# Expert phase: gathered token rows are transposed by DMA on the sync queue instead of by TensorE and ScalarE

A Trainium2 kernel in raw Bass, reviewed for correctness before it was run.

## The reference

~~~python
import numpy as np
import jax
import jax.numpy as jnp
def _softmax(x, axis=-1):
    return jax.nn.softmax(x, axis=axis)
def _gelu(x):
    return jax.nn.gelu(x, approximate=True)
def _silu(x):
    return jax.nn.silu(x)
def _sigmoid(x):
    return jax.nn.sigmoid(x)
def _layernorm(x, axis=-1, eps=1e-05):
    m = jnp.mean(x, axis=axis, keepdims=True)
    v = jnp.var(x, axis=axis, keepdims=True)
    return (x - m) / jnp.sqrt(v + eps)
def _scatter_add(tgt, idx, src, axis=0):
    return tgt.at[idx].add(src)
def _segment_sum(src, seg, n):
    return jax.ops.segment_sum(src, seg, n)
kernel_name = 'mk_adaln_d1_jaxref_r4_538580'
def setup_inputs(seed: int=0):
    np.random.seed(seed)
    _w = jnp.asarray
    def _L0_attn_setup():
        import jax, jax.numpy as jnp
        import numpy as np
        D_MODEL = 256
        N_HEADS = 16
        WINDOW = 64
        S_DIM = 128
        BATCH = 1
        SEQ = 1024
        EPS = 1e-05
        def _layernorm(x, g, b):
            mu = jnp.mean(x, -1, keepdims=True)
            var = jnp.mean((x - mu) ** 2, -1, keepdims=True)
            return (x - mu) * jax.lax.rsqrt(var + EPS) * g + b
        def _windowed_attn(xn, W_qkv, W_O, b_O):
            Bq, T, d = xn.shape
            H, Dh, C = (N_HEADS, d // N_HEADS, WINDOW)
            N = T // C
            qkv = xn @ W_qkv
            q, k, v = jnp.split(qkv, 3, axis=-1)
            def blk(t):
                return t.reshape(Bq, T, H, Dh).transpose(0, 2, 1, 3).reshape(Bq, H, N, C, Dh)
            Qb, Kb, Vb = (blk(q), blk(k), blk(v))
            def win(t):
                prev = jnp.concatenate([jnp.zeros_like(t[:, :, :1]), t[:, :, :-1]], axis=2)
                return jnp.concatenate([prev, t], axis=3)
            Kw, Vw = (win(Kb), win(Vb))
            scores = jnp.einsum('bhncd,bhnkd->bhnck', Qb, Kw) / np.sqrt(Dh).astype(np.float32)
            qi = jnp.arange(C)[:, None]
            kk = jnp.arange(2 * C)[None, :]
            band = (kk > qi) & (kk <= qi + C)
            mask = jnp.where((jnp.arange(N) == 0)[:, None, None], band & (kk >= C), band)
            scores = jnp.where(mask[None, None], scores, -jnp.inf)
            p = jax.nn.softmax(scores, axis=-1)
            o = jnp.einsum('bhnck,bhnkd->bhncd', p, Vw)
            o = o.reshape(Bq, H, T, Dh).transpose(0, 2, 1, 3).reshape(Bq, T, d)
            return o @ W_O + b_O
        key = jax.random.key(seed)
        ks = jax.random.split(key, 10)
        d, s = (D_MODEL, S_DIM)
        def w(k, shape, fan_in):
            return jax.random.normal(k, shape, jnp.float32) * fan_in ** (-0.5)
        return {'x': jax.random.normal(ks[0], (BATCH, SEQ, d), jnp.float32), 'ln1_g': jnp.ones((d,), jnp.float32), 'ln1_b': jnp.zeros((d,), jnp.float32), 'ln2_g': jnp.ones((d,), jnp.float32), 'ln2_b': jnp.zeros((d,), jnp.float32), 'W_qkv': w(ks[1], (d, 3 * d), d), 'W_O': w(ks[2], (d, d), d), 'b_O': jnp.zeros((d,), jnp.float32), 'W_ug': w(ks[3], (d, s + d), d), 'b_ug': jnp.zeros((s + d,), jnp.float32), 'B_w': w(ks[4], (d, s), d), 'A': jax.random.uniform(ks[5], (s,), jnp.float32, -0.1, 0.1), 'C_w': w(ks[6], (s, d), s), 'mlp_W1': w(ks[7], (d, 4 * d), d), 'mlp_b1': jnp.zeros((4 * d,), jnp.float32), 'mlp_W2': w(ks[8], (4 * d, d), 4 * d), 'mlp_b2': jnp.zeros((d,), jnp.float32)}
    _L0_attn_in = _L0_attn_setup()
    def _L0_ffn_setup():
        import jax, jax.numpy as jnp
        import numpy as np
        ALPHA = 1.702
        LIMIT = 9.0
        TOP_K = 2
        def swiglu(x):
            g, v = (x[..., 0::2], x[..., 1::2])
            g = jnp.clip(g, None, LIMIT)
            v = jnp.clip(v, -LIMIT, LIMIT)
            return g * jax.nn.sigmoid(ALPHA * g) * (v + 1)
        key = jax.random.key(seed)
        ks = jax.random.split(key, 6)
        B, L, D = (2, 512, 256)
        E, F = (8, 512)
        s_gate = 1.0 / np.sqrt(D)
        s1 = 1.0 / np.sqrt(D)
        s2 = 1.0 / np.sqrt(F)
        return {'x': jax.random.normal(ks[0], (B, L, D), dtype=jnp.float32), 'gate_w': jax.random.normal(ks[1], (D, E), dtype=jnp.float32) * s_gate, 'dense_1_w': jax.random.normal(ks[2], (E, 2 * F, D), dtype=jnp.float32) * s1, 'dense_1_b': jnp.zeros((E, 2 * F), dtype=jnp.float32), 'dense_2_w': jax.random.normal(ks[3], (E, D, F), dtype=jnp.float32) * s2, 'dense_2_b': jnp.zeros((E, D), dtype=jnp.float32)}
    _L0_ffn_in = _L0_ffn_setup()
    _L0_c = _w((lambda *s: np.random.randn(*s).astype(np.float32) * 0.05)(16, 256))
    _L0_wmod = _w((lambda *s: np.random.randn(*s).astype(np.float32) * 0.05)(256, 6 * 256) * 256 ** (-0.5))
    _d = {'L0_attn_x': _L0_attn_in['x'], 'L0_attn_ln1_g': _L0_attn_in['ln1_g'], 'L0_attn_ln1_b': _L0_attn_in['ln1_b'], 'L0_attn_ln2_g': _L0_attn_in['ln2_g'], 'L0_attn_ln2_b': _L0_attn_in['ln2_b'], 'L0_attn_W_qkv': _L0_attn_in['W_qkv'], 'L0_attn_W_O': _L0_attn_in['W_O'], 'L0_attn_b_O': _L0_attn_in['b_O'], 'L0_attn_W_ug': _L0_attn_in['W_ug'], 'L0_attn_b_ug': _L0_attn_in['b_ug'], 'L0_attn_B_w': _L0_attn_in['B_w'], 'L0_attn_A': _L0_attn_in['A'], 'L0_attn_C_w': _L0_attn_in['C_w'], 'L0_attn_mlp_W1': _L0_attn_in['mlp_W1'], 'L0_attn_mlp_b1': _L0_attn_in['mlp_b1'], 'L0_attn_mlp_W2': _L0_attn_in['mlp_W2'], 'L0_attn_mlp_b2': _L0_attn_in['mlp_b2'], 'L0_ffn_gate_w': _L0_ffn_in['gate_w'], 'L0_ffn_dense_1_w': _L0_ffn_in['dense_1_w'], 'L0_ffn_dense_1_b': _L0_ffn_in['dense_1_b'], 'L0_ffn_dense_2_w': _L0_ffn_in['dense_2_w'], 'L0_ffn_dense_2_b': _L0_ffn_in['dense_2_b'], 'L0_c': _L0_c, 'L0_wmod': _L0_wmod}
    _x0 = _d['L0_attn_x']
    _d['L0_attn_x'] = jax.random.normal(jax.random.fold_in(jax.random.key(seed), 1), (16, 512, 256), dtype=_x0.dtype)
    del _x0
    return _d
def reference(L0_attn_x, L0_attn_ln1_g, L0_attn_ln1_b, L0_attn_ln2_g, L0_attn_ln2_b, L0_attn_W_qkv, L0_attn_W_O, L0_attn_b_O, L0_attn_W_ug, L0_attn_b_ug, L0_attn_B_w, L0_attn_A, L0_attn_C_w, L0_attn_mlp_W1, L0_attn_mlp_b1, L0_attn_mlp_W2, L0_attn_mlp_b2, L0_ffn_gate_w, L0_ffn_dense_1_w, L0_ffn_dense_1_b, L0_ffn_dense_2_w, L0_ffn_dense_2_b, L0_c, L0_wmod):
    def _L0_attn_ref(x, ln1_g, ln1_b, ln2_g, ln2_b, W_qkv, W_O, b_O, W_ug, b_ug, B_w, A, C_w, mlp_W1, mlp_b1, mlp_W2, mlp_b2):
        import jax, jax.numpy as jnp
        import numpy as np
        D_MODEL = 256
        N_HEADS = 16
        WINDOW = 64
        S_DIM = 128
        BATCH = 1
        SEQ = 1024
        EPS = 1e-05
        def _layernorm(x, g, b):
            mu = jnp.mean(x, -1, keepdims=True)
            var = jnp.mean((x - mu) ** 2, -1, keepdims=True)
            return (x - mu) * jax.lax.rsqrt(var + EPS) * g + b
        def _windowed_attn(xn, W_qkv, W_O, b_O):
            Bq, T, d = xn.shape
            H, Dh, C = (N_HEADS, d // N_HEADS, WINDOW)
            N = T // C
            qkv = xn @ W_qkv
            q, k, v = jnp.split(qkv, 3, axis=-1)
            def blk(t):
                return t.reshape(Bq, T, H, Dh).transpose(0, 2, 1, 3).reshape(Bq, H, N, C, Dh)
            Qb, Kb, Vb = (blk(q), blk(k), blk(v))
            def win(t):
                prev = jnp.concatenate([jnp.zeros_like(t[:, :, :1]), t[:, :, :-1]], axis=2)
                return jnp.concatenate([prev, t], axis=3)
            Kw, Vw = (win(Kb), win(Vb))
            scores = jnp.einsum('bhncd,bhnkd->bhnck', Qb, Kw) / np.sqrt(Dh).astype(np.float32)
            qi = jnp.arange(C)[:, None]
            kk = jnp.arange(2 * C)[None, :]
            band = (kk > qi) & (kk <= qi + C)
            mask = jnp.where((jnp.arange(N) == 0)[:, None, None], band & (kk >= C), band)
            scores = jnp.where(mask[None, None], scores, -jnp.inf)
            p = jax.nn.softmax(scores, axis=-1)
            o = jnp.einsum('bhnck,bhnkd->bhncd', p, Vw)
            o = o.reshape(Bq, H, T, Dh).transpose(0, 2, 1, 3).reshape(Bq, T, d)
            return o @ W_O + b_O
        xn = _layernorm(x, ln1_g, ln1_b)
        attn = _windowed_attn(xn, W_qkv, W_O, b_O)
        ug = xn @ W_ug + b_ug
        u = ug[..., :S_DIM]
        g = jax.nn.sigmoid(ug[..., S_DIM:])
        drive = xn @ B_w + u
        def step(s, ut):
            s2 = A * s + ut
            return (s2, s2)
        s0 = jnp.zeros((x.shape[0], S_DIM), x.dtype)
        _, states = jax.lax.scan(step, s0, drive.transpose(1, 0, 2))
        y_ssm = jnp.einsum('tbs,sd->btd', states, C_w)
        x = x + g * attn + (1.0 - g) * y_ssm
        h = _layernorm(x, ln2_g, ln2_b)
        x = x + jax.nn.gelu(h @ mlp_W1 + mlp_b1, approximate=False) @ mlp_W2 + mlp_b2
        return x
    def _L0_ffn_ref(x, gate_w, dense_1_w, dense_1_b, dense_2_w, dense_2_b):
        import jax, jax.numpy as jnp
        import numpy as np
        ALPHA = 1.702
        LIMIT = 9.0
        TOP_K = 2
        def swiglu(x):
            g, v = (x[..., 0::2], x[..., 1::2])
            g = jnp.clip(g, None, LIMIT)
            v = jnp.clip(v, -LIMIT, LIMIT)
            return g * jax.nn.sigmoid(ALPHA * g) * (v + 1)
        B, L, D = x.shape
        xf = x.reshape(B * L, D)
        gate = xf @ gate_w
        weights, sel = jax.lax.top_k(gate, k=TOP_K)
        weights = jax.nn.softmax(weights, axis=-1)
        h = jnp.einsum('ecd,td->tec', dense_1_w, xf) + dense_1_b[None]
        h = swiglu(h)
        y = jnp.einsum('edf,tef->ted', dense_2_w, h) + dense_2_b[None]
        y_sel = jnp.take_along_axis(y, sel[:, :, None], axis=1)
        out = jnp.einsum('tkd,tk->td', y_sel, weights)
        return out.reshape(B, L, D)
    x = L0_attn_x
    mod = (_silu(L0_c) @ L0_wmod).reshape(L0_c.shape[0], 6, 1, -1)
    sa, ca, ga, sb, cb, gb = (mod[:, 0], mod[:, 1], mod[:, 2], mod[:, 3], mod[:, 4], mod[:, 5])
    ga = (2 * (ga >= 0) - 1) * jnp.maximum(jnp.abs(ga), 0.25)
    gb = (2 * (gb >= 0) - 1) * jnp.maximum(jnp.abs(gb), 0.25)
    h = _layernorm(x, axis=-1) * (1 + ca) + sa
    x = x + ga * _L0_attn_ref(h, L0_attn_ln1_g, L0_attn_ln1_b, L0_attn_ln2_g, L0_attn_ln2_b, L0_attn_W_qkv, L0_attn_W_O, L0_attn_b_O, L0_attn_W_ug, L0_attn_b_ug, L0_attn_B_w, L0_attn_A, L0_attn_C_w, L0_attn_mlp_W1, L0_attn_mlp_b1, L0_attn_mlp_W2, L0_attn_mlp_b2)
    h = _layernorm(x, axis=-1) * (1 + cb) + sb
    x = x + gb * _L0_ffn_ref(h, L0_ffn_gate_w, L0_ffn_dense_1_w, L0_ffn_dense_1_b, L0_ffn_dense_2_w, L0_ffn_dense_2_b)
    return x
_drawn_inputs = setup_inputs
def setup_inputs(seed=0):
    import zlib
    import numpy as np
    out = dict(_drawn_inputs(seed))
    spreads = {'L0_attn_ln1_g': (1.0, 0.2),
     'L0_attn_ln1_b': (0.0, 0.1),
     'L0_attn_ln2_g': (1.0, 0.2),
     'L0_attn_ln2_b': (0.0, 0.358),
     'L0_attn_b_O': (0.0, 0.39),
     'L0_attn_b_ug': (0.0, 0.339),
     'L0_attn_mlp_b1': (0.0, 0.375),
     'L0_attn_mlp_b2': (0.0, 0.1),
     'L0_ffn_dense_1_b': (0.0, 0.395),
     'L0_ffn_dense_2_b': (0.0, 0.47)}
    factors = {'L0_attn_A': 2.945}
    for name, (base, spread) in spreads.items():
        noise = np.random.default_rng([zlib.crc32(name.encode()), seed]).standard_normal(out[name].shape)
        drawn = base * np.exp(spread * noise) if base else spread * noise
        out[name] = jnp.asarray(drawn.astype(out[name].dtype))
    for name, factor in factors.items():
        out[name] = (out[name] * factor).astype(out[name].dtype)
    return out
~~~

## The kernel before

This version passed the check below.

Parts that the change does not touch are left out, as marked.

~~~python
import math
from contextlib import ExitStack
import concourse.bass as bass
from concourse import mybir
ALU = mybir.AluOpType
ACT = mybir.ActivationFunctionType
AX = mybir.AxisListType
F32 = mybir.dt.float32
F16 = mybir.dt.float16
BF16 = mybir.dt.bfloat16
I32 = mybir.dt.int32
U32 = mybir.dt.uint32
P = 128
D = 256
KD = D // P
L = 512
TT = L // P
WIN = 64
NW = L // WIN
H = 16
DH = D // H
PAIRS = H // 2
S = 128
FM = 4 * D
FMC = FM // P
E = 8
F = 512
FC = F // P
EPS = 1e-5
MASKED = -1e30
SCALE = DH ** -0.5
SEED, NEWTON, SHIFT = 3, 12, 2
ROOT = 13
PIECE = 2 * F + FC // 2 * D
ROWS = 256
SENDS = 4
BLANK = 3 * ROWS
# ... lines 38 to 42 left out
class Memory:
    def __init__(self, nc, ctx, phase):
        self.nc, self.ctx, self.phase = nc, ctx, phase
    def sb(self, name, shape, dt=F32):
        return self.ctx.enter_context(self.nc.sbuf_tensor(self.phase + name, shape, dt))
    def ps(self, name, shape, dt=F32):
        return self.ctx.enter_context(self.nc.psum_tensor(self.phase + name, shape, dt))
    def counter(self, name, per=1):
        return Counter(self.ctx.enter_context(self.nc.semaphore(self.phase + name)), per)
def wait_alone(eng, sem, value, passed):
    eng.wait_ge(sem, value).then_inc(passed.sem, 1)
def seed_inverse_root(dve, sig, i, n, var, v, y):
    dve.tensor_scalar(v, var, EPS, None, ALU.add).then_inc(sig.sem, 1)
# ... lines 56 to 58 left out
    dve.tensor_scalar(y.bitcast(I32), y.bitcast(I32), -1.0, float(0x5F3759DF), ALU.mult, ALU.add
                      ).then_inc(sig.sem, 1)
def refine_inverse_root(pool, sig, i, n, v, y, a, passed):
    for _ in range(3):
        for op in (lambda: pool.tensor_tensor(a, y, y, ALU.mult),
# ... lines 64 to 67 left out
            n += 1
            wait_alone(pool, sig.sem, sig.at(i, n), passed)
def inverse_root(dve, sig, i, var, v, y, a):
    n = 0
# ... lines 72 to 87 left out
class Startup:
    def __init__(self, nc, ctx, din, w, scratch, out, n_rows, banks):
# ... lines 90 to 109 left out
        self.blank = m.sb("blank", [P, BLANK, 2])
        self.zeros = m.sb("zeros", [P, ROWS // P, 2 * D])
        self.brow = m.sb("brow", [1, 3, D])
        self.parts = m.sb("parts", [1, 3, 3, D], BF16)
# ... lines 114 to 169 left out
    def store_blanks(self, sp):
# ... lines 171 to 174 left out
        for dst, width in ((xs, 2 * D), (out, D)):
            sp.dma_start(dst[self.n_rows:self.n_rows + ROWS, :].rearrange("(r p) d -> p r d", p=P),
                         self.zeros[:, :, 0:width]).then_inc(self.blank_out.sem, 16)
    def tanh(self, act):
        act.wait_ge(self.c_in.sem, 16)
        act.activation(self.th[:], self.cT[:], ACT.Tanh, scale=0.5).then_inc(self.c_made.sem, 1)
    def high_part(self, act, j):
# ... lines 182 to 184 left out
        else:
            self.arrived(act, j)
        act.copy(dst[0][:], self.stage[j][:]).then_inc(self.high.sem, 1)
    def low_part(self, eng, j, done):
        dst = self.jobs[j][0]
# ... lines 190 to 242 left out
    def negate(self, dve):
        dve.wait_ge(self.low.sem, 6)
        for part in range(2):
            dve.tensor_scalar(self.w["nc"][part][:], self.w["c"][part][:], -1.0, None, ALU.mult
                              ).then_inc(self.shaped.sem, 1)
    def split_rows(self, pool):
# ... lines 249 to 256 left out
    def constants(self, pool):
# ... lines 258 to 264 left out
        step(pool.affine_select(out=self.w["identf"][:], in_=self.w["identf"][:], compare_op=ALU.is_equal, fill=0.0,
                                base=0, pattern=[[-1, P]], channel_multiplier=1))
        for name in ("identb", "identh"):
            step(pool.tensor_copy(self.w[name][:], self.w["identf"][:]))
        pool.sem_inc(self.made.sem, 1)
# ... lines 270 to 310 left out
    def blanks(self, pool):
        pool.memset(self.zeros[:], 0.0).then_inc(self.blanked.sem, 1)
        pool.memset(self.blank[:], 0.0).then_inc(self.blanked.sem, 1)
        pool.wait_ge(self.blanked.sem, 2)
        pool.iota(self.blank[:, :, 0:1].bitcast(I32), pattern=[[0, BLANK // ROWS], [1, ROWS]], base=self.n_rows,
                  channel_multiplier=0).then_inc(self.blanked.sem, 1)
def mixer(nc, din, w, keep, scratch, out, NB):
    with ExitStack() as ctx:
# ... lines 319 to 330 left out
        xTf = m.sb("xTf", [P, KD, L])
        Qh = m.sb("Qh", [P, 2, NW, 2, WIN], F16)
        Ql = m.sb("Ql", [P, 2, NW, 2, WIN], F16)
        xTh, xTl, V, mx = (w[n] for n in ("xTh", "xTl", "V", "mx"))
        Kt = m.sb("Kt", [P, 2, 2, L], F16)
        Kz = w["Kz"]
        drv = m.sb("drv", [P, L])
        st = m.sb("st", [P, L])
        sth = m.sb("sth", [P, L], F16)
        stl = m.sb("stl", [P, L], F16)
        prob = m.sb("prob", [P, 2, PAIRS * P])
        rden = m.sb("rden", [P, 2, KD, WIN])
        on = m.sb("on", [P, 2, KD, WIN])
        oTh = m.sb("oTh", [P, 2, L], F16)
        oTl = m.sb("oTl", [P, 2, L], F16)
        mix = m.sb("mix", [P, TT, D])
        sc = m.ps("sc", [P, 4, 512])
        pj = m.ps("pj", [P, 2, 512])
        pv = m.ps("pv", [P, 512])
        pm = m.ps("pm", [P, 512])
        maxT = pm[:, 0:P // 2].bitcast(BF16)
        x_bank = k_bank = [sc[:, 0, :], sc[:, 1, :]]
# ... lines 353 to 410 left out
        NORMS = {2: (5, 6), 3: (7,), NW: (8,)}
# ... lines 412 to 419 left out
        def _(sp):
# ... lines 421 to 432 left out
            def body(b, more):
# ... lines 434 to 448 left out
                gate = scratch["mod"][bass.ds(b, 1), 5 * D:6 * D].to_broadcast([P, D])
                for n, (part, t) in enumerate((("gate", 0), ("gate", 1), ("x", 0), ("gate", 2), ("x", 1), ("gate", 3),
                                               ("x", 2), ("x", 3))):
                    if more and n == 0:
                        sp.wait_ge(s_h.sem, s_h.at(b, 4))
                    else:
                        sp.wait_ge(maxed.sem, maxed.at(b, n + 1))
                    if part == "gate":
                        sp.dma_start(scratch["xs"][bass.ds(b * L + t * P, P), D:2 * D], gate
                                     ).then_inc(gate_out.sem, 16)
# ... lines 459 to 466 left out
                sp.dma_start(scratch["x1"][bass.ds(b, 1), :, :].rearrange("a (t p) d -> p (a t) d", p=P),
                             x1[:]).then_inc(x1_out.sem, 16)
            for part in (slice(0, P // 2), slice(P // 2, P)):
                sp.dma_start(x[part, 0, :], din["x"][0, part, :]).then_inc(x_in.sem, 16)
            for t in range(1, TT):
                load_tile(0, t)
# ... lines 473 to 671 left out
        def _(act):
            def affine(b):
# ... lines 674 to 679 left out
                for k in range(KD):
                    act.wait_ge(xT_f.sem, xT_f.at(b, k + 1))
                    act.copy(xTh[:, k, WIN:], xTf[:, k, :]).then_inc(xT_hi.sem, 1)
            def normalize_x1(b, tiles):
                done = (NB, NEWTON) if isinstance(b, int) and b == NB - 2 else (b + 2, 2 * NEWTON)
# ... lines 685 to 689 left out
            def high_keys(b):
                for c in range(2):
                    act.wait_ge(k_mm.sem, k_mm.at(b, c + 1))
                    act.copy(Kt[:, 0, c, :], k_bank[c]).then_inc(k_hi.sem, 1)
            def open_gates(b, u):
                act.wait_ge(gate_mm.sem, gate_mm.at(b, u + 1))
# ... lines 696 to 699 left out
            def body(b, last):
# ... lines 701 to 710 left out
                for u in range(4):
                    act.wait_ge(v_mm.sem, v_mm.at(b, u + 1))
                    blocks = V[:, 2 * u:2 * u + 2].rearrange("p n i a (c d) -> p (n i) (a c) d", c=2)
                    act.copy(blocks[:, :, 0:4:3, :],
                             v_bank[u].rearrange("p (m a d) -> p m a d", m=2 * PAIRS, a=2)
                             ).then_inc(v_sb.sem, 1)
                for s in steps:
# ... lines 718 to 722 left out
                    if s == 1:
                        act.wait_ge(scanned.sem, scanned.at(b, 1))
                        act.copy(sth[:], st[:]).then_inc(st_hi.sem, 1)
                    if s < 2:
                        open_gates(b, s)
                    if 0 <= s - 3 < NW:
                        n = s - 3
                        act.wait_ge(o_norm.sem, o_norm.at(b, n + 1))
                        act.copy(oTh[:, :, WIN * n:WIN * n + WIN], on[:, n % 2, :, :]).then_inc(oT_hi.sem, 1)
                    if s in (6, 7) and not (isinstance(b, int) and b == 0):
                        normalize_x1(b - 1, (2 * s - 12, 2 * s - 11))
# ... lines 734 to 772 left out
        def normalize(dve, b, src, half, done):
            dve.wait_ge(s_rstd.sem, s_rstd.at(b, NEWTON + half * (NEWTON + SHIFT)))
            for t in range(TT):
                dve.tensor_scalar(nrm[:, t, :], src[:, t, :], mv[:, t, 0:1], rs[:, t:t + 1], ALU.subtract,
                                  ALU.mult).then_inc(done.sem, 1)
        def layer_norms(dve, b, part):
            if part == 0:
                dve.wait_ge(x_in.sem, x_in.at(b, 16 * TT + 16))
                moments(dve, b, x, range(TT))
            if part == 1:
                aggregate(dve, b, 0)
            if part == 2:
                dve.wait_ge(xT_mm.sem, xT_mm.at(b, 0))
                normalize(dve, b, x, 0, s_norm0)
            if part == 5:
                dve.wait_ge(s_h.sem, s_h.at(b, 2))
                moments(dve, b, h, (0, 1))
            if part == 6:
                moments(dve, b, h, (2, 3))
            if part == 7:
                aggregate(dve, b, 1)
            if part == 8:
                normalize(dve, b, h, 1, s_norm1)
        @block.vector
        def _(dve):
# ... lines 798 to 817 left out
            def body(b, last):
# ... lines 819 to 834 left out
                for s in steps:
# ... lines 836 to 854 left out
                    if not last:
                        for part in NORMS.get(s, ()):
                            layer_norms(dve, b + 1, part)
                    elif s == 3:
                        aggregate(dve, NB, 1)
# ... lines 860 to 973 left out
ROUTE = 20
GATE_TOP = 9.0 / (1.0 + math.exp(-1.702 * 9.0))
HB = 4
POOLED = (0, 1, 2, 3)
def mlp(nc, din, w, x_w, scratch, out, NB, keep, capacity):
    assert NB <= 2 * E
    with ExitStack() as ctx:
# ... lines 981 to 989 left out
        xTf = m.sb("xTf", [P, KD, L])
        xT = [m.sb(n, [P, KD, L], F16) for n in ("xTh", "xTl")]
        hid = m.sb("hid", [P, HB, L])
        hd = [m.sb(n, [P, FMC, L], F16) for n in ("hidh", "hidl")]
        stage = m.sb("stage", [P, PIECE])
        piece = expert_pieces(din, x_w, stage)
        x2 = m.sb("x2", [P, TT, D])
        h2 = m.sb("h2", [P, TT, D])
        rows = m.sb("rows", [P, TT, 2, D], F16)
        entry = m.sb("entry", [P, SENDS, TT, 2, 2])
        gap = m.sb("gap", [P, TT])
        ids = m.sb("ids", [P, TT])
        hT = m.sb("hT", [P, TT, 4, P], F16)
        lg = m.sb("lg", [P, TT, E])
        srt = m.sb("srt", [P, TT, 8])
# ... lines 1005 to 1013 left out
        tiles = Plan(nc, ctx, keep, capacity, n_tiles(NB))
        pj = m.ps("pj", [P, 2, 512])
        po = m.ps("po", [P, 2, 512])
        pt = m.ps("pt", [P, 2, 1024], F16)
        pg = m.ps("pg", [P, 512])
        pp = m.ps("pp", [P, 512])
        base = keep["base"]
        n1_in, n1_out, x1_out = keep["n1_in"], keep["n1_out"], keep["x1_out"]
# ... lines 1022 to 1100 left out
        def _(pe):
# ... lines 1102 to 1110 left out
            def hidden(b, c):
# ... lines 1112 to 1115 left out
                for k in range(KD):
                    last = hi_lo_products(pe, pj[:, c % 2, :], [a[:, k, c * P:(c + 1) * P] for a in w["w1"]],
                                          [a[:, k, :] for a in xT], k == 0, k == KD - 1)
                last.then_inc(hid_mm.sem, 1)
            def project(b, t):
# ... lines 1121 to 1128 left out
            def transpose_rows(a):
                pe.wait_ge(row_lo.sem, row_lo.at(a, 1))
                for u in range(2):
                    for t in (2 * u, 2 * u + 1):
                        for i in range(2):
                            for k in range(KD):
                                at = ((t % 2) * 4 + i * 2 + k) * P
                                last = pe.transpose(pt[:, u, at:at + P], rows[:, t, i, k * P:(k + 1) * P],
                                                    w["identh"][:])
                    last.then_inc(hT_mm.sem, 1)
            def gate(a):
# ... lines 1140 to 1178 left out
        def _(act):
            def copy_rows(a):
                for u in range(2):
                    act.wait_ge(hT_mm.sem, hT_mm.at(a, u + 1))
                    act.copy(hT[:, 2 * u:2 * u + 2, :, :].rearrange("p t i q -> p (t i q)"), pt[:, u, :]
                             ).then_inc(hT_sb.sem, 1)
            def x_parts(b):
# ... lines 1186 to 1189 left out
                for k in range(KD):
                    act.wait_ge(xT_f.sem, xT_f.at(b, k + 1))
                    act.copy(xT[0][:, k, :], xTf[:, k, :]).then_inc(xT_hi.sem, 1)
            def weigh(a):
                act.wait_ge(route.sem, route.at(a, 13))
# ... lines 1195 to 1202 left out
            def body(b, behind, last):
                if behind >= 3:
                    weigh(b - 3)
                for c in range(FMC + 1):
# ... lines 1207 to 1215 left out
                    if c > 0:
                        act.wait_ge(hid_f.sem, hid_f.at(b, c))
                        act.copy(hd[0][:, c - 1, :], hid[:, (c - 1) % HB, :]).then_inc(hid_hi.sem, 1)
                if not last:
                    x_parts(b + 1)
                if behind >= 2:
                    copy_rows(b - 2)
                act.wait_ge(piece_in.sem, piece_in.at(b, 32))
                for _, area, places in piece(b):
                    act.copy(places[0], area).then_inc(piece_hi.sem, 1)
            x_parts(0)
            loop(act, body)
            weigh(NB - 3)
            store_rows(NB - 2)
            copy_rows(NB - 2)
            store_x2(NB - 1)
            weigh(NB - 2)
            store_rows(NB - 1)
            copy_rows(NB - 1)
            weigh(NB - 1)
            act.wait_ge(x2_out.sem, 16 * NB)
            act.wait_ge(row_out.sem, 16 * NB)
        @block.vector
        def _(dve):
# ... lines 1240 to 1247 left out
            def moments_x2(a):
                for t in range(TT):
                    dve.wait_ge(x2_sb.sem, x2_sb.at(a, t + 1))
                    dve.bn_stats(stats[:, t, :], x2[:, t, :]).then_inc(t_stats.sem, 1)
            def deviations(passed):
                wait_alone(dve, t_stats.sem, t_stats.at(passed, 4), dve_passed)
                for t in range(TT):
                    dve.bn_aggr(mv[:, t, :], stats[:, t, :]).then_inc(t_aggr.sem, 1)
                dve.wait_ge(t_aggr.sem, t_aggr.at(passed, 4))
                inverse_root(dve, root, passed, mv[:, :, 1], ve[:], rs[:], nt[:])
            def scale_x2(a):
                dve.wait_ge(sh_in.sem, sh_in.at(a, 16))
# ... lines 1260 to 1323 left out
            def low_x(b):
                for k in range(KD):
                    dve.wait_ge(xT_hi.sem, xT_hi.at(b, k + 1))
                    dve.tensor_tensor(xT[1][:, k, :], xTf[:, k, :], xT[0][:, k, :], ALU.subtract
                                      ).then_inc(xT_lo.sem, 1)
            def add_x1(b, t):
# ... lines 1330 to 1420 left out
class Plan:
# ... lines 1422 to 1438 left out
    def make(self, dve):
# ... lines 1440 to 1445 left out
        for n, ins in enumerate((
            lambda: dve.tensor_tensor(cnt[:], base[:], self.start[:], ALU.subtract),
            lambda: dve.tensor_scalar(cnti[:], cnt[:], float(ROWS - 1), None, ALU.add),
            lambda: dve.tensor_scalar(cnti[:], cnti[:], ROWS.bit_length() - 1, None, ALU.logical_shift_right),
            lambda: dve.tensor_copy(whole[:], cnti[:]),
            lambda: dve.tensor_tensor_scan(cum[:], ones[:], whole[:], 0.0, ALU.mult, ALU.add),
# ... lines 1452 to 1456 left out
            lambda: dve.tensor_tensor(first[:], tile[:], before[:], ALU.subtract),
            lambda: dve.tensor_scalar(first[:], first[:], float(ROWS), None, ALU.mult),
            lambda: dve.scalar_tensor_tensor(out=first[:], in0=ex[:], scalar=float(self.capacity), in1=first[:],
                                             op0=ALU.mult, op1=ALU.add),
# ... lines 1461 to 1469 left out
    w2 = din["x_w2"].rearrange("e (h f p) d -> (e h) p f d", p=P, f=half)
    stage1, stage2 = stage[:, 0:2 * F], stage[:, 2 * F:].rearrange("p (f d) -> p f d", f=half)
    def piece(j):
        return ((w1[bass.ds(j, 1), :, :].rearrange("a p n -> (a p) n"), stage1,
                 [a[:, bass.ds(j, 1), :].rearrange("p a n -> p (a n)") for a in x["w1"]]),
                (w2[bass.ds(j, 1), :, :, :].rearrange("a p f d -> (a p) f d"), stage2,
                 [a[:, bass.ds(j, 1), :, :].rearrange("p a f d -> p (a f) d") for a in x["w2"]]))
    return piece
def expert_weights(nc, din, x, first):
    with ExitStack() as inner:
        m = Memory(nc, inner, "xload_")
        stage = m.sb("stage", [P, PIECE])
        piece = expert_pieces(din, x, stage)
        jobs = [part for j in range(first, 2 * E) for part in piece(j)]
        loaded, split, split_hi = (m.counter(n) for n in ("loaded", "split", "split_hi"))
        block = inner.enter_context(nc.Block(no_gpsimd_drain=True))
        @block.sync
        def _(sp):
            for n, (src, area, _) in enumerate(jobs):
                sp.wait_ge(split.sem, max(n - 1, 0))
                sp.dma_start(area, src).then_inc(loaded.sem, 16)
                sp.wait_ge(loaded.sem, 16 * (n + 1))
        @block.scalar
        def _(act):
            for n, (_, area, places) in enumerate(jobs):
                act.wait_ge(loaded.sem, 16 * (n + 1))
                act.copy(places[0], area).then_inc(split_hi.sem, 1)
        @block.vector
        def _(dve):
            for n, (_, area, places) in enumerate(jobs):
                dve.wait_ge(split_hi.sem, n + 1)
                dve.tensor_tensor(places[1], area, places[0], ALU.subtract).then_inc(split.sem, 1)
def experts(nc, w, x, keep, scratch, out, capacity, n_tiles):
    RT = ROWS // P
    SLOTS = 6
    LEAD = 3
    last_row = E * capacity
    groups = n_tiles // SLOTS
    assert n_tiles % SLOTS == 0 and groups > 2
    with ExitStack() as ctx:
        m = Memory(nc, ctx, "experts_")
        entry = m.sb("entry", [P, SLOTS, RT, 2])
        rows = m.sb("rows", [P, SLOTS, RT, 2 * D])
        tokens = rows[:].bitcast(F16)
        xT = m.sb("xT", [P, 2, 2, KD, ROWS], F16)
        g = m.sb("g", [P, 2, 2 * ROWS])
        v = m.sb("v", [P, 2, 2 * ROWS])
        hf = m.sb("hf", [P, 2, 2 * ROWS])
        h = [m.sb(n, [P, 2, FC, ROWS], F16) for n in ("hh", "hl")]
        y = m.sb("y", [P, 2, RT, D])
        pt = m.ps("pt", [P, 2 * KD, ROWS], F16)
        pg = m.ps("pg", [P, 2, 512])
        pv = m.ps("pv", [P, 2, 512])
        py = m.ps("py", [P, 2, 512])
        entry_in = [m.counter(f"entry_in{s}", 16) for s in range(SLOTS)]
        row_in = [m.counter(f"row_in{s}", 16 * RT) for s in range(SLOTS)]
        turned = m.counter("turned", 1)
        xT_sb = m.counter("xT_sb", 1)
        up_mm = m.counter("up_mm", 2)
        g_sb, v_sb, v_cut = m.counter("g_sb", 4), m.counter("v_sb", 4), m.counter("v_cut", 2)
        h_f, h_hi, h_lo = m.counter("h_f", 2), m.counter("h_hi", 2), m.counter("h_lo", 2)
        down_mm = m.counter("down_mm", 1)
        y_sb = m.counter("y_sb", 1)
        y_gated = m.counter("y_gated", RT)
        passed = m.counter("passed")
        added = [m.counter(f"added{s}", 16 * RT) for s in range(SLOTS)]
        block = ctx.enter_context(nc.Block(no_gpsimd_drain=True))
        def loop(eng, body):
            for s in range(SLOTS):
                body(s, 0, s)
            with eng.Fori(1, groups - 1) as i:
                for s in range(SLOTS):
                    body(i * SLOTS + s, i, s)
            for s in range(SLOTS):
                body((groups - 1) * SLOTS + s, groups - 1, s)
        def left(tile, ahead):
            return not isinstance(tile, int) or tile + ahead < n_tiles
        def slot_after(i, s, ahead):
            return i + (s + ahead) // SLOTS, (s + ahead) % SLOTS
        def expert_of(eng, tile):
            return eng.value_load(keep["tiles"][0:1, 0, bass.ds(tile, 1)], min_val=0, max_val=E - 1)
        def row_of(eng, tile):
            return eng.value_load(keep["tiles"][0:1, 1, bass.ds(tile, 1)], min_val=0, max_val=last_row)
        def flat(ap, u, q):
            return ap[:, u, 2 * q:2 * q + 2, :].rearrange("p f r -> p (f r)")
        @block.sync
        def _(sp):
            def load(tile, i, s):
                r = row_of(sp, tile)
                sp.wait_ge(added[s].sem, added[s].at(i, 0))
                sp.dma_start(entry[:, s, :, :], scratch["queue"][bass.ds(r, ROWS), :].rearrange(
                    "(t p) d -> p t d", p=P)).then_inc(entry_in[s].sem, 16)
            def body(tile, i, s):
                if left(tile, LEAD + 1):
                    load(tile + LEAD + 1, *slot_after(i, s, LEAD + 1))
            for s in range(LEAD + 1):
                load(s, 0, s)
            loop(sp, body)
        @block.tensor
        def _(pe):
            def turn(tile, i, s):
                u = s % 2
                pe.wait_ge(row_in[s].sem, row_in[s].at(i + 1, 0))
                pe.wait_ge(xT_sb.sem, xT_sb.at(tile, 0))
                for t in range(RT):
                    for part in range(2 * KD):
                        last = pe.transpose(pt[:, part, t * P:(t + 1) * P], tokens[:, s, t, part * P:(part + 1) * P],
                                            w["identh"][:])
                last.then_inc(turned.sem, 1)
            def up(tile, u, e):
                pe.wait_ge(xT_sb.sem, xT_sb.at(tile, 1))
                for q in range(2):
                    pe.wait_ge(g_sb.sem, g_sb.at(tile - 1, 2 * q + 2))
                    pe.wait_ge(v_sb.sem, v_sb.at(tile - 1, 2 * q + 2))
                    for part, bank in ((0, pg), (1, pv)):
                        for f in range(2):
                            col = part * F + (2 * q + f) * P
                            for k in range(KD):
                                last = hi_lo_products(
                                    pe, bank[:, q, f * ROWS:(f + 1) * ROWS],
                                    [a[:, bass.ds(e * KD + k, 1), col:col + P].rearrange("p a n -> p (a n)")
                                     for a in x["w1"]],
                                    [xT[:, u, i, k, :] for i in range(2)], k == 0, k == KD - 1)
                    last.then_inc(up_mm.sem, 1)
            def down(tile, u, e):
                pe.wait_ge(h_lo.sem, h_lo.at(tile, 2))
                pe.wait_ge(y_sb.sem, y_sb.at(tile - 1, 0))
                for t in range(RT):
                    for f in range(FC):
                        last = hi_lo_products(
                            pe, py[:, u, t * D:(t + 1) * D], [a[:, u, f, t * P:(t + 1) * P] for a in h],
                            [a[:, bass.ds(e * 2 + f // 2, 1), f % 2, :].rearrange("p a n -> p (a n)") for a in x["w2"]],
                            f == 0, f == FC - 1)
                last.then_inc(down_mm.sem, 1)
            def body(tile, i, s):
                first = isinstance(tile, int) and tile == 0
                e_up = expert_of(pe, tile)
                e_down = None if first else expert_of(pe, tile - 1)
                up(tile, s % 2, e_up)
                if not first:
                    down(tile - 1, 1 - s % 2, e_down)
                if left(tile, 2):
                    turn(tile + 2, *slot_after(i, s, 2))
            turn(0, 0, 0)
            turn(1, 0, 1)
            loop(pe, body)
            down(n_tiles - 1, 1, expert_of(pe, n_tiles - 1))
        @block.scalar
        def _(act):
            def copy_rows(tile, u):
                act.wait_ge(turned.sem, turned.at(tile, 1))
                act.copy(xT[:, u, :, :, :].rearrange("p i k r -> p (i k) r"), pt[:]).then_inc(xT_sb.sem, 1)
            def body(tile, i, s):
                u = s % 2
                e = expert_of(act, tile)
                def gates_and_values(q):
                    act.wait_ge(h_f.sem, h_f.at(tile - 1, q + 1))
                    act.wait_ge(up_mm.sem, up_mm.at(tile, q + 1))
                    for dst, bank, bias, fn, done in ((g, pg, 0, ACT.Gelu_apprx_sigmoid, g_sb),
                                                      (v, pv, FC, ACT.Identity, v_sb)):
                        for f in range(2):
                            act.activation(dst[:, q, f * ROWS:(f + 1) * ROWS], bank[:, q, f * ROWS:(f + 1) * ROWS], fn,
                                           bias=x["b1"][:, bass.ds(e, 1), bias + 2 * q + f]).then_inc(done.sem, 1)
                def high(q):
                    act.wait_ge(down_mm.sem, down_mm.at(tile - 1, 0))
                    act.wait_ge(h_f.sem, h_f.at(tile, q + 1))
                    act.copy(flat(h[0], u, q), hf[:, q, :]).then_inc(h_hi.sem, 1)
                gates_and_values(0)
                gates_and_values(1)
                high(0)
                high(1)
                if left(tile, 2):
                    copy_rows(tile + 2, u)
            copy_rows(0, 0)
            copy_rows(1, 1)
            loop(act, body)
        @block.vector
        def _(dve):
            def body(tile, i, s):
                u = s % 2
                def cut(q):
                    dve.wait_ge(v_sb.sem, v_sb.at(tile, 2 * q + 2))
                    dve.tensor_scalar(v[:, q, :], v[:, q, :], -8.0, 10.0, ALU.max, ALU.min).then_inc(v_cut.sem, 1)
                def hidden(q):
                    dve.wait_ge(g_sb.sem, g_sb.at(tile, 2 * q + 2))
                    dve.wait_ge(v_cut.sem, v_cut.at(tile, q + 1))
                    dve.wait_ge(h_lo.sem, h_lo.at(tile - 1, q + 1))
                    dve.scalar_tensor_tensor(out=hf[:, q, :], in0=g[:, q, :], scalar=GATE_TOP, in1=v[:, q, :],
                                             op0=ALU.min, op1=ALU.mult).then_inc(h_f.sem, 1)
                def low(q):
                    dve.wait_ge(h_hi.sem, h_hi.at(tile, q + 1))
                    dve.tensor_tensor(flat(h[1], u, q), hf[:, q, :], flat(h[0], u, q), ALU.subtract
                                      ).then_inc(h_lo.sem, 1)
                cut(0)
                hidden(0)
                cut(1)
                hidden(1)
                low(0)
                low(1)
                if not (isinstance(tile, int) and tile == 0):
                    finish(tile - 1, *slot_after(i, s, -1))
            def finish(tile, i, s):
                u = s % 2
                e = expert_of(dve, tile)
                before = slot_after(i, s, -2)
                dve.wait_ge(down_mm.sem, down_mm.at(tile, 1))
                dve.wait_ge(added[before[1]].sem, added[before[1]].at(before[0] + 1, 0))
                dve.tensor_tensor(y[:, u, :, :], py[:, u, :].rearrange("p (t d) -> p t d", t=RT),
                                  x["b2"][:, bass.ds(e, 1), :].to_broadcast([P, RT, D]), ALU.add
                                  ).then_inc(y_sb.sem, 1)
                dve.wait_ge(y_sb.sem, y_sb.at(tile, 1))
                for t in range(RT):
                    dve.scalar_tensor_tensor(out=y[:, u, t, :], in0=y[:, u, t, :], scalar=entry[:, s, t, 1:2],
                                             in1=rows[:, s, t, D:2 * D], op0=ALU.mult, op1=ALU.mult
                                             ).then_inc(y_gated.sem, 1)
            loop(dve, body)
            finish(n_tiles - 1, groups - 1, SLOTS - 1)
        @block.gpsimd
        def _(pool):
            def gather(tile, i, s):
                wait_alone(pool, turned.sem, turned.at(tile - SLOTS, 1), passed)
                wait_alone(pool, y_gated.sem, y_gated.at(tile - SLOTS, RT), passed)
                wait_alone(pool, entry_in[s].sem, entry_in[s].at(i + 1, 0), passed)
                for t in range(RT):
                    pool.indirect_dma_start(
                        out=rows[:, s, t, :], out_offset=None, in_=scratch["xs"],
                        in_offset=bass.IndirectOffsetOnAxis(ap=entry[:, s, t, 0:1].bitcast(I32), axis=0)
                    ).then_inc(row_in[s].sem, 16)
            def scatter(tile, i, s):
                before = slot_after(i, s, -1)
                wait_alone(pool, added[before[1]].sem, added[before[1]].at(before[0] + 1, 0), passed)
                wait_alone(pool, y_gated.sem, y_gated.at(tile, RT), passed)
                for t in range(RT):
                    pool.indirect_dma_start(
                        out=out, out_offset=bass.IndirectOffsetOnAxis(
                            ap=entry[:, s, t, 0:1].bitcast(I32), axis=0),
                        in_=y[:, s % 2, t, :], in_offset=None, compute_op=ALU.add).then_inc(added[s].sem, 16)
            def body(tile, i, s):
                if left(tile, LEAD):
                    gather(tile + LEAD, *slot_after(i, s, LEAD))
                if not (isinstance(tile, int) and tile == 0):
                    scatter(tile - 1, *slot_after(i, s, -1))
            for s in range(LEAD):
                gather(s, 0, s)
            loop(pool, body)
            scatter(n_tiles - 1, groups - 1, SLOTS - 1)
            for s in range(SLOTS):
                pool.wait_ge(added[s].sem, added[s].at(groups, 0))
def n_tiles(NB):
    n = 2 * NB * L // ROWS + E - 1
    return n + -n % 6
def program(nc, din, out, scratch, NB):
    capacity = NB * L + ROWS
    with ExitStack() as ctx:
        m = Memory(nc, ctx, "w_")
        w = {}
        keep = {"base": m.sb("base", [P, E]), "tiles": m.sb("tiles", [1, 2, n_tiles(NB)], I32)}
        def const(name, shape, dt=F32):
            w[name] = m.sb(name, shape, dt)
        def halves(name, k, n):
            w[name] = [m.sb(f"{name}_{part}", [P, k, n], F16) for part in ("hi", "lo")]
        const("identf", [P, P])
        const("identb", [P, P], BF16)
        const("identh", [P, P], F16)
        with ExitStack() as dense:
            m = Memory(nc, dense, "w_")
            halves("gate", KD, E)
            const("ones", [P, P], BF16)
            const("before", [P, P], BF16)
            const("b23", [P, D], BF16)
            for name, k in (("g1", KD), ("b1", KD), ("g2", KD), ("b2", KD), ("mb1", FMC), ("bu", 1), ("A", 1)):
# ... lines 1741 to 1746 left out
            with ExitStack() as mixer_only:
# ... lines 1748 to 1763 left out
                for name in ("xTh", "xTl"):
                    const(name, [P, KD, WIN + L], F16)
                const("Kz", [P, 2, 2, 2, WIN + L], F16)
                const("V", [P, NW, PAIRS, 2, 2 * DH])
                const("halfone", [P, 2, 2 * DH])
                mixer(nc, din, w, keep, scratch, out, NB)
            m = Memory(nc, dense, "x_")
            x = {"w1": [m.sb(f"w1{i}", [P, 2 * E, 2 * F], F16) for i in range(2)],
                 "w2": [m.sb(f"w2{i}", [P, 2 * E, FC // 2, D], F16) for i in range(2)],
                 "b1": m.sb("b1", [P, E, 2 * FC]), "b2": m.sb("b2", [P, E, D])}
            mlp(nc, din, w, x, scratch, out, NB, keep, capacity)
# ... lines 1775 to 1777 left out
def launch_arrays(inputs):
# ... lines 1779 to 1781 left out
    NB = a["x"].shape[0]
# ... lines 1783 to 1799 left out
def build(nc, arrays):
    NB = arrays["x"].shape[0]
    capacity = NB * L + ROWS
    din = {n: nc.dram_tensor(f"in_{n}", v.shape, mybir.dt.from_np(v.dtype), kind="ExternalInput").ap()
           for n, v in arrays.items()}
    out = nc.dram_tensor("out", (NB * L + ROWS, D), F32, kind="ExternalOutput").ap()
    queue_rows = E * capacity + ROWS
    queue_rows += -queue_rows % BLANK
    scratch = {}
    for name, shape, dt in (("mod", (NB, 6 * D), F32), ("x1", (NB, L, D), F32), ("n1", (NB, L, D), F32),
                            ("xs", (NB * L + ROWS, 2 * D), F32), ("queue", (queue_rows, 2), F32)):
        scratch[name] = nc.dram_tensor(f"scratch_{name}", shape, dt).ap()
    program(nc, din, out, scratch, NB)
def kernel(**inputs):
# ... lines 1814 to 1817 left out
    NB = arrays["x"].shape[0]
# ... lines 1819 to 1822 left out
~~~

## The change

The change takes the transposes of the gathered fp16 token rows off TensorE and the PSUM evacuation off ScalarE. The sync engine now issues two DMA transposes per tile that write straight from `tokens` into `xT`. This removes the PSUM tensor `pt` and the counter `xT_sb`, and `turned` becomes a DMA counter of `16 * RT` per tile. Each transpose is issued two tiles ahead, once the matmuls that read the same half of `xT` have finished.

~~~diff
--- before.py
+++ after.py
@@ -1516,16 +1516,14 @@
         v = m.sb("v", [P, 2, 2 * ROWS])
         hf = m.sb("hf", [P, 2, 2 * ROWS])
         h = [m.sb(n, [P, 2, FC, ROWS], F16) for n in ("hh", "hl")]
         y = m.sb("y", [P, 2, RT, D])
-        pt = m.ps("pt", [P, 2 * KD, ROWS], F16)
         pg = m.ps("pg", [P, 2, 512])
         pv = m.ps("pv", [P, 2, 512])
         py = m.ps("py", [P, 2, 512])
         entry_in = [m.counter(f"entry_in{s}", 16) for s in range(SLOTS)]
         row_in = [m.counter(f"row_in{s}", 16 * RT) for s in range(SLOTS)]
-        turned = m.counter("turned", 1)
-        xT_sb = m.counter("xT_sb", 1)
+        turned = m.counter("turned", 16 * RT)
         up_mm = m.counter("up_mm", 2)
         g_sb, v_sb, v_cut = m.counter("g_sb", 4), m.counter("v_sb", 4), m.counter("v_cut", 2)
         h_f, h_hi, h_lo = m.counter("h_f", 2), m.counter("h_hi", 2), m.counter("h_lo", 2)
         down_mm = m.counter("down_mm", 1)
@@ -1558,27 +1556,30 @@
                 r = row_of(sp, tile)
                 sp.wait_ge(added[s].sem, added[s].at(i, 0))
                 sp.dma_start(entry[:, s, :, :], scratch["queue"][bass.ds(r, ROWS), :].rearrange(
                     "(t p) d -> p t d", p=P)).then_inc(entry_in[s].sem, 16)
+            def turn(tile, i, s):
+                u = s % 2
+                sp.wait_ge(row_in[s].sem, row_in[s].at(i + 1, 0))
+                sp.wait_ge(up_mm.sem, up_mm.at(tile - 1, 0))
+                for t in range(RT):
+                    sp.dma_start_transpose(
+                        xT[:, u, :, :, t * P:(t + 1) * P].rearrange("p i k r -> p (i k) r"), tokens[:, s, t, 0:2 * D]
+                    ).then_inc(turned.sem, 16)
             def body(tile, i, s):
+                if left(tile, 2):
+                    turn(tile + 2, *slot_after(i, s, 2))
                 if left(tile, LEAD + 1):
                     load(tile + LEAD + 1, *slot_after(i, s, LEAD + 1))
             for s in range(LEAD + 1):
                 load(s, 0, s)
+            turn(0, 0, 0)
+            turn(1, 0, 1)
             loop(sp, body)
         @block.tensor
         def _(pe):
-            def turn(tile, i, s):
-                u = s % 2
-                pe.wait_ge(row_in[s].sem, row_in[s].at(i + 1, 0))
-                pe.wait_ge(xT_sb.sem, xT_sb.at(tile, 0))
-                for t in range(RT):
-                    for part in range(2 * KD):
-                        last = pe.transpose(pt[:, part, t * P:(t + 1) * P], tokens[:, s, t, part * P:(part + 1) * P],
-                                            w["identh"][:])
-                last.then_inc(turned.sem, 1)
             def up(tile, u, e):
-                pe.wait_ge(xT_sb.sem, xT_sb.at(tile, 1))
+                pe.wait_ge(turned.sem, turned.at(tile + 1, 0))
                 for q in range(2):
                     pe.wait_ge(g_sb.sem, g_sb.at(tile - 1, 2 * q + 2))
                     pe.wait_ge(v_sb.sem, v_sb.at(tile - 1, 2 * q + 2))
                     for part, bank in ((0, pg), (1, pv)):
@@ -1607,19 +1608,12 @@
                 e_down = None if first else expert_of(pe, tile - 1)
                 up(tile, s % 2, e_up)
                 if not first:
                     down(tile - 1, 1 - s % 2, e_down)
-                if left(tile, 2):
-                    turn(tile + 2, *slot_after(i, s, 2))
-            turn(0, 0, 0)
-            turn(1, 0, 1)
             loop(pe, body)
             down(n_tiles - 1, 1, expert_of(pe, n_tiles - 1))
         @block.scalar
         def _(act):
-            def copy_rows(tile, u):
-                act.wait_ge(turned.sem, turned.at(tile, 1))
-                act.copy(xT[:, u, :, :, :].rearrange("p i k r -> p (i k) r"), pt[:]).then_inc(xT_sb.sem, 1)
             def body(tile, i, s):
                 u = s % 2
                 e = expert_of(act, tile)
                 def gates_and_values(q):
@@ -1637,12 +1631,8 @@
                 gates_and_values(0)
                 gates_and_values(1)
                 high(0)
                 high(1)
-                if left(tile, 2):
-                    copy_rows(tile + 2, u)
-            copy_rows(0, 0)
-            copy_rows(1, 1)
             loop(act, body)
         @block.vector
         def _(dve):
             def body(tile, i, s):
@@ -1686,9 +1676,9 @@
             finish(n_tiles - 1, groups - 1, SLOTS - 1)
         @block.gpsimd
         def _(pool):
             def gather(tile, i, s):
-                wait_alone(pool, turned.sem, turned.at(tile - SLOTS, 1), passed)
+                wait_alone(pool, turned.sem, turned.at(tile - SLOTS + 1, 0), passed)
                 wait_alone(pool, y_gated.sem, y_gated.at(tile - SLOTS, RT), passed)
                 wait_alone(pool, entry_in[s].sem, entry_in[s].at(i + 1, 0), passed)
                 for t in range(RT):
                     pool.indirect_dma_start(
~~~

## The check

The check is the build for the chip, then a run in the instruction-level simulator with its race detector on. The run must end, and the outputs must be finite and agree with the reference within bounds. The ways it can end:

A. it passes
B. a data race: two accesses to the same memory (SBUF, PSUM or DRAM) that nothing orders, a PSUM bank conflict among them
C. a semaphore race: a wait that different increments can meet, or an increment or clear that is not ordered with a wait and can change what the wait sees
D. deadlock or hang: instructions wait on each other for ever, whether the build finds the cycle, the simulator stops, or the run times out
E. NaN or inf turns up in an output or on the way
F. wrong values: finite, but they differ from the reference by more than the check allows
G. a read of memory that was never written or still holds another tile's data, or an access out of bounds
H. the build refuses the kernel: no space, an operand or instruction that the hardware rules do not allow, or a check of the builder such as low-precision accumulation
I. the chip stops the program with an error

## The review, before the run

**Sizes.** With NB = 16, `n_tiles` is 64 + 7 rounded up to 72, so `groups` is 12. RT = 2, so `turned` rises by 32 per tile in two steps of 16.

**Ordering on `xT`.** Slot `u` is written by `turn(tile)` and read by `up(tile)`.
- Reuse is guarded by `sp.wait_ge(up_mm.sem, up_mm.at(tile - 1, 0))`. For `turn(tile+2)` this is 2(tile+1), so both increments of `up(tile)` are in. Safe.
- In the other direction, `up` waits on `turned.at(tile + 1, 0)` = 32(tile+1). This wait is only as good as the source of the increments.

**Who can raise `turned`.** `turn(0)` and `turn(1)` are issued back to back. `turn(1)` waits on `row_in[1]` and on `up_mm.at(0, 0)` = 0, and neither says anything about the DMAs of `turn(0)`. Four transposes, each adding 16 to one semaphore, can therefore be in flight together.
- PE's first wait is for 32. The t=0 and t=1 increments of tile 0 meet it, but so do t=0 of tile 0 and t=0 of tile 1.
- The steady state is the same. When `turn(k+2)` issues, `up(k)` is finished, so tile k has landed. Nothing requires `turn(k+1)` to have landed. PE's wait for 32(k+2) starts from a base of 32(k+1), and one DMA of each of the two tiles can fill it.
- Sharing the sync queue does not help. The Trainium skill's DMA page says completion is not FIFO per issuing engine, and asks for one semaphore per in-flight slot.

The surrounding code already keeps that rule. `entry_in`, `row_in` and `added` are lists with one counter per slot. `expert_weights` waits `sp.wait_ge(loaded.sem, 16 * (n + 1))` before its next load, although the other stage area may be free. `turned` was a single counter safely while PE raised it in program order. As a DMA counter it has neither protection. A fix is one counter per `xT` half, or a wait for the previous tile's full count before the next `turn`.

**Gather reuse of `rows[s]`.** `turned.at(tile - SLOTS + 1, 0)` has the right value: tile 6 needs 32. The `y_gated` wait beside it also implies that the old tile passed through `up`, but only through the same ambiguous wait.

**Deadlock.** SP now runs `turn(tile+2)` before `load(tile+4)`.
- `turn(tile+2)` needs the gather of tile+2, whose entry load was issued in SP body tile-2, and `up(tile)`, whose transpose was issued in body tile-2.
- `load(tile+4)` needs the scatter of tile-2, which depends on nothing SP issues later. No cycle.
- `left(tile, 2)` stops at tile 71, so there are 72 turns and a final count of 2304, which the last `up` waits for.

**Other dependencies once carried by `xT_sb`.** `pg`/`pv` are guarded by `g_sb` and `v_sb`, `h` by `down_mm`, `hf` by `h_lo`, and `py` by `y_sb`. None relied on the removed ScalarE copy. No use of `pt` remains in the experts phase.

**Layout.** The source is 128 × 512 fp16, the two halves of D = 256. The destination `p (i k) r` merges strides 512 and 256 cleanly into [128, 4, 128]. Column block `i*KD + k` matches the old `part` index if the builder splits columns by 128.

**Transpose rules.** The element is 2 bytes, the row count is a multiple of 16, the destination is SBUF with 512-byte steps between column blocks, and the queue is HWDGE. Only SP transposes, so no two transposing streams meet. What remains is whether the builder accepts an SBUF source with a three-dimensional output.

**Numerics.** A transpose moves bits, so nothing is rounded. Earlier negative waits such as `g_sb.at(tile - 1, ...)` show that `at` tolerates tile 0.

**Least trusted place:** the single `turned` semaphore shared by overlapping DMAs of consecutive tiles.

A 0.10, B 0.04, C 0.71, D 0.01, E 0.01, F 0.03, G 0.01, H 0.08, I 0.01

Forecast: C

## The result

The version failed with a semaphore race.

~~~text
SemaphoreRace: PE (I-8019) waits for semaphore $233 experts_turned >= 32, which can be met by SP (I-7647) (incremented it to 16), SP (I-7648) (incremented it to 32) and also by SP (I-7651) (incremented it to 48), SP (I-7652) (incremented it to 64): on hardware the wait may pass after either.
~~~

## The repair

A later version passed the same check. Against the failing version:

~~~diff
--- before.py
+++ after.py
@@ -1516,19 +1516,20 @@
         v = m.sb("v", [P, 2, 2 * ROWS])
         hf = m.sb("hf", [P, 2, 2 * ROWS])
         h = [m.sb(n, [P, 2, FC, ROWS], F16) for n in ("hh", "hl")]
         y = m.sb("y", [P, 2, RT, D])
         pg = m.ps("pg", [P, 2, 512])
         pv = m.ps("pv", [P, 2, 512])
         py = m.ps("py", [P, 2, 512])
         entry_in = [m.counter(f"entry_in{s}", 16) for s in range(SLOTS)]
         row_in = [m.counter(f"row_in{s}", 16 * RT) for s in range(SLOTS)]
-        turned = m.counter("turned", 16 * RT)
+        turned = [m.counter(f"turned{u}", 16 * RT) for u in range(2)]
+        sp_passed = m.counter("sp_passed")
         up_mm = m.counter("up_mm", 2)
         g_sb, v_sb, v_cut = m.counter("g_sb", 4), m.counter("v_sb", 4), m.counter("v_cut", 2)
         h_f, h_hi, h_lo = m.counter("h_f", 2), m.counter("h_hi", 2), m.counter("h_lo", 2)
         down_mm = m.counter("down_mm", 1)
         y_sb = m.counter("y_sb", 1)
         y_gated = m.counter("y_gated", RT)
         passed = m.counter("passed")
         added = [m.counter(f"added{s}", 16 * RT) for s in range(SLOTS)]
         block = ctx.enter_context(nc.Block(no_gpsimd_drain=True))
@@ -1553,38 +1554,38 @@
         @block.sync
         def _(sp):
             def load(tile, i, s):
                 r = row_of(sp, tile)
                 sp.wait_ge(added[s].sem, added[s].at(i, 0))
                 sp.dma_start(entry[:, s, :, :], scratch["queue"][bass.ds(r, ROWS), :].rearrange(
                     "(t p) d -> p t d", p=P)).then_inc(entry_in[s].sem, 16)
             def turn(tile, i, s):
                 u = s % 2
-                sp.wait_ge(row_in[s].sem, row_in[s].at(i + 1, 0))
-                sp.wait_ge(up_mm.sem, up_mm.at(tile - 1, 0))
+                wait_alone(sp, row_in[s].sem, row_in[s].at(i + 1, 0), sp_passed)
+                wait_alone(sp, up_mm.sem, up_mm.at(tile - 1, 0), sp_passed)
                 for t in range(RT):
                     sp.dma_start_transpose(
                         xT[:, u, :, :, t * P:(t + 1) * P].rearrange("p i k r -> p (i k) r"), tokens[:, s, t, 0:2 * D]
-                    ).then_inc(turned.sem, 16)
+                    ).then_inc(turned[u].sem, 16)
             def body(tile, i, s):
                 if left(tile, 2):
                     turn(tile + 2, *slot_after(i, s, 2))
                 if left(tile, LEAD + 1):
                     load(tile + LEAD + 1, *slot_after(i, s, LEAD + 1))
             for s in range(LEAD + 1):
                 load(s, 0, s)
             turn(0, 0, 0)
             turn(1, 0, 1)
             loop(sp, body)
         @block.tensor
         def _(pe):
-            def up(tile, u, e):
-                pe.wait_ge(turned.sem, turned.at(tile + 1, 0))
+            def up(tile, pair, u, e):
+                pe.wait_ge(turned[u].sem, turned[u].at(pair + 1, 0))
                 for q in range(2):
                     pe.wait_ge(g_sb.sem, g_sb.at(tile - 1, 2 * q + 2))
                     pe.wait_ge(v_sb.sem, v_sb.at(tile - 1, 2 * q + 2))
                     for part, bank in ((0, pg), (1, pv)):
                         for f in range(2):
                             col = part * F + (2 * q + f) * P
                             for k in range(KD):
                                 last = hi_lo_products(
                                     pe, bank[:, q, f * ROWS:(f + 1) * ROWS],
@@ -1600,19 +1601,19 @@
                         last = hi_lo_products(
                             pe, py[:, u, t * D:(t + 1) * D], [a[:, u, f, t * P:(t + 1) * P] for a in h],
                             [a[:, bass.ds(e * 2 + f // 2, 1), f % 2, :].rearrange("p a n -> p (a n)") for a in x["w2"]],
                             f == 0, f == FC - 1)
                 last.then_inc(down_mm.sem, 1)
             def body(tile, i, s):
                 first = isinstance(tile, int) and tile == 0
                 e_up = expert_of(pe, tile)
                 e_down = None if first else expert_of(pe, tile - 1)
-                up(tile, s % 2, e_up)
+                up(tile, i * (SLOTS // 2) + s // 2, s % 2, e_up)
                 if not first:
                     down(tile - 1, 1 - s % 2, e_down)
             loop(pe, body)
             down(n_tiles - 1, 1, expert_of(pe, n_tiles - 1))
         @block.scalar
         def _(act):
             def body(tile, i, s):
                 u = s % 2
                 e = expert_of(act, tile)
@@ -1671,19 +1672,19 @@
                 for t in range(RT):
                     dve.scalar_tensor_tensor(out=y[:, u, t, :], in0=y[:, u, t, :], scalar=entry[:, s, t, 1:2],
                                              in1=rows[:, s, t, D:2 * D], op0=ALU.mult, op1=ALU.mult
                                              ).then_inc(y_gated.sem, 1)
             loop(dve, body)
             finish(n_tiles - 1, groups - 1, SLOTS - 1)
         @block.gpsimd
         def _(pool):
             def gather(tile, i, s):
-                wait_alone(pool, turned.sem, turned.at(tile - SLOTS + 1, 0), passed)
+                wait_alone(pool, turned[s % 2].sem, turned[s % 2].at((i - 1) * (SLOTS // 2) + s // 2 + 1, 0), passed)
                 wait_alone(pool, y_gated.sem, y_gated.at(tile - SLOTS, RT), passed)
                 wait_alone(pool, entry_in[s].sem, entry_in[s].at(i + 1, 0), passed)
                 for t in range(RT):
                     pool.indirect_dma_start(
                         out=rows[:, s, t, :], out_offset=None, in_=scratch["xs"],
                         in_offset=bass.IndirectOffsetOnAxis(ap=entry[:, s, t, 0:1].bitcast(I32), axis=0)
                     ).then_inc(row_in[s].sem, 16)
             def scatter(tile, i, s):
                 before = slot_after(i, s, -1)
~~~

## Which parts matter

Each of these was run through the same check:

- the repair without its part at lines 1562 to 1563 (from `sp.wait_ge(row_in[s].sem, row_in[s].at(i + 1, 0))`) of the failing version: passed the check

## Why

The fault is one DMA counter shared by two tiles that can be in flight together. `turned = m.counter("turned", 16 * RT)` is raised by every transpose through `.then_inc(turned.sem, 16)`. RT is 2, so each tile adds 32.

On SP, `turn(0, 0, 0)` and `turn(1, 0, 1)` stand one after the other before `loop(sp, body)`. The second call waits for `row_in[1]` and for `up_mm.at(0, 0)`, which is 0. Neither wait says that the DMAs of tile 0 have landed, so four transposes can be outstanding on one semaphore.

The tool's counts follow from this. The first four increments take the counter to 16, 32, 48 and 64. The first two belong to `turn(0, ...)`, the next two to `turn(1, ...)`.

PE's wait for >= 32 is `pe.wait_ge(turned.sem, turned.at(tile + 1, 0))` in `up` for tile 0. If DMAs complete in another order, the value 32 can come from one transpose of each tile, or from both transposes of tile 1. The wait then passes while part or all of tile 0's half of `xT` is not yet written.

The loop has the same shape. `turn(tile + 2)` waits for the matmuls of `tile`, but nothing on SP waits for the transposes of `tile + 1`. The tool message names only the wait for 32; it reports nothing on the later waits.

The cure in the repair is `turned = [m.counter(f"turned{u}", 16 * RT) for u in range(2)]`, with the increment on `turned[u].sem` and PE's wait on `turned[u].at(pair + 1, 0)`. SLOTS is even, so a tile's half is `s % 2`, and its place within that half is `i * (SLOTS // 2) + s // 2`.

The next transposes to raise `turned[u]` are those two tiles later. They wait on `up_mm.at(tile - 1, 0)`, so the matmuls that waited for the full count of this half have already finished. While PE waits for 32(pair + 1), only the two transposes of that one tile can add to the counter. The value therefore has a single meaning, so the repair orders the accesses and does not merely quiet the check.

The extra `pair` argument of `up` and the new expression in `gather` carry the same numbering to the two waiters. For slot `s` of trip `i`, `gather` needs the tile six earlier, which is pair `(i - 1) * (SLOTS // 2) + s // 2`, plus one for its completion.

The change of SP's two waits to `wait_alone(..., sp_passed)` is not needed to pass the check, because the repair without its part at lines 1562 to 1563 passed. `sp_passed` then has no use.

The evidence does not settle whether the old `gather` wait on the shared counter would have been reported by itself. It does not show what values the failing version would have produced. Keeping one counter and making SP wait for the previous tile's full count before the next `turn` would also remove the ambiguity, at the cost of overlap (not run).

## On a chip

Yes, it could do harm: PE could start `up` on a half of `xT` that is partly stale or unwritten and give wrong values with no error. This rests on the Trainium skill's page "DMA: Bandwidth & Descriptors", which says that a DMA's semaphore is raised by engines finishing independently and reports stale data read on trn2 when two DMAs in flight shared one semaphore. This kernel's failing version is not shown running on a chip.

## The review in hindsight

The review was right, and named the pair of tiles that the tool reported. The deciding step was to ask what `turn(1)` waits for: "neither says anything about the DMAs of `turn(0)`". From there it listed the increments that could meet PE's wait for 32 and found a mixture of the two tiles. The comparison with `entry_in`, `row_in` and `added`, which are split by slot, pointed to the repair that was later made, one counter per half of `xT`.

One step is looser than it reads. "When `turn(k+2)` issues, `up(k)` is finished, so tile k has landed" takes `up(k)`'s wait as sound, although that wait is the ambiguous one. The conclusion does not depend on it, since the overlap with tile k+1 alone is enough.

## What to carry to other kernels

When work moves from a compute engine to DMA, look again at every semaphore it raised: a running total that was exact under program order can be ambiguous once two DMAs on that semaphore can be in flight and a wait asks for less than all of their increments. For each wait, list all increments that may arrive before it passes, and check that the value cannot be made up from a later transfer. Give each in-flight buffer its own semaphore, and check that the buffer's reuse guard keeps the next DMA on it behind the consumer's wait.
